# A change to a kernel

A Trainium2 kernel in Tile for eight cores. Each change is traced through the code before it is run; then its result is given, and at the end why.

## The inputs

From the reference program:

~~~python
kernel_name = 'mk_conv_preact_d2_conv_nhwc256_f8c1e7'
~~~

The reference program's inputs, by name, type and shape, before any split over the cores:

~~~text
x: bfloat16 [1, 128, 256, 256]
L0_conv_ln_w: bfloat16 [128, 256, 256]
L0_conv_ln_b: bfloat16 [128, 256, 256]
L0_conv_wq: bfloat16 [256, 128]
L0_conv_wk: bfloat16 [256, 128]
L0_conv_wv: bfloat16 [256, 128]
L0_conv_wb: bfloat16 [4, 128]
L0_conv_wg_w: bfloat16 [256, 128]
L0_conv_wg_b: bfloat16 [256]
L0_conv_wrep_w: bfloat16 [128, 256]
L0_conv_wrep_b: bfloat16 [128]
L1_conv_nonbatched_bias: bfloat16 [1, 8, 256, 256]
L1_conv_Wq: bfloat16 [256, 256]
L1_conv_Wk: bfloat16 [256, 256]
L1_conv_Wv: bfloat16 [256, 256]
L1_conv_Wg: bfloat16 [256, 256]
L1_conv_gating_bias: bfloat16 [256]
L1_conv_Wo: bfloat16 [256, 256]
L1_conv_bo: bfloat16 [256]
~~~

## The kernel

This version passes the check below. Parts that the changes do not touch are left out, as marked.

~~~python
import concourse.bass as bass
import concourse.tile as tile
from concourse import mybir
from concourse.libnrt import ArmIdentity
from concourse.masks import make_identity
from concourse.kernels.custom_comms.mesh import (
    tile_mesh_allgather_device,
    tile_mesh_alltoall_device,
)
from concourse.kernels.custom_comms.operand import get_peer_info
dt = mybir.dt
ACT = mybir.ActivationFunctionType
# ... lines 13 to 18 left out
BF, FH, F32, FR = dt.bfloat16, dt.float16, dt.float32, dt.float32r
GROUPS = [list(range(8))]
CORE3 = ("core_a", "core_b", "hbm")
ROWS = 32
CH = 16
# ... lines 24 to 29 left out
def kernel(tc, ins, outs):
    nc = tc.nc
    out = outs[0]
    PE, DVE, SC, POOL = nc.tensor, nc.vector, nc.scalar, nc.gpsimd
    stage = nc.dram_tensor("gather_stage", [8, CH, 256, 256], BF)
    with tc.sbuf_pool(name="const", bufs=1) as cp:
        id_b = cp.tile([128, 128], BF, name="id_b")
        id_h = cp.tile([128, 128], FH, name="id_h")
        ones_b = cp.tile([128, 128], BF, name="ones_b")
        ones_n = cp.tile([128, 128], BF, name="ones_n")
        POOL.memset(ones_n[:], 2.0**-18)
        DVE.memset(ones_b[:], 1.0)
        make_identity(nc, id_b[:])
        make_identity(nc, id_h[:])
        shift = cp.tile([128, 1], F32, name="shift")
        DVE.memset(shift[:], -20.0)
        w1 = {n: cp.tile([128, 2, 256], BF, name="w1_" + n) for n in ("q", "k", "v", "g", "o")}
# ... lines 47 to 53 stand in the diff
        gbr = cp.tile([128, 4], BF, name="gbr")
        blk = cp.tile([128, 128], F32, name="blk")
        blk3 = blk[:].rearrange("p (g e) -> p g e", e=8)
        POOL.memset(blk[:], 1.0 / 64.0)
        POOL.affine_select(out=blk3, in_=blk3, compare_op=ALU.is_ge, fill=0.0, base=0,
                           pattern=[[-8, 16], [0, 8]], channel_multiplier=1)
        POOL.affine_select(out=blk3, in_=blk3, compare_op=ALU.is_ge, fill=0.0, base=7,
                           pattern=[[8, 16], [0, 8]], channel_multiplier=-1)
        Mp = [cp.tile([128, 2, 4, 32], BF, name=f"Mp{a}") for a in range(4)]
# ... lines 63 to 68 stand in the diff
        flag = cp.tile([128, 1], mybir.dt.int32, name="flag")
        ones_f = cp.tile([128, 128], F32, name="ones_f")
        DVE.memset(ones_f[:], 1.0)
        with (
            tc.sbuf_pool(name="l0", bufs=1) as lp,
            tc.sbuf_pool(name="l0w", bufs=2) as wp,
            tc.psum_pool(name="ps0", bufs=1) as ps,
        ):
            def bank(shape, dtype=F32, name="m"):
                return ps.tile(shape, dtype, name=name, tag="m", bufs=4)
            def pair_bank(shape, name="S"):
                return ps.tile(shape, F32, name=name, tag="S", bufs=2)
            x = lp.tile([128, ROWS, 256], BF, name="x")
            lb = lp.tile([128, ROWS, 256], BF, name="lb", tag="B")
            with tc.manual_schedule(engines={mybir.EngineType.SP}):
# ... lines 84 to 94 left out
                for t in range(2):
                    rs = slice(16 * t, 16 * t + 16)
# ... lines 97 to 103 left out
                for t in range(16):
                    sq = wp.tile([128, 512], BF, name="sq", bufs=3)
                    xc = x[:, 2 * t : 2 * t + 2].rearrange("p r j -> p (r j)")
                    if t % 2:
                        SC.activation(sq[:], xc, ACT.Square)
# ... lines 109 to 113 left out
                for a in range(2):
                    DVE.tensor_reduce(
# ... lines 116 to 118 left out
                        ALU.add,
                    )
                stall = lp.tile([128, 8, 64], F32, name="stall", tag="ga")
                tile_mesh_allgather_device(tc, stall[:], st[:], "R p f -> S p R f", replica_groups=GROUPS)
                DVE.tensor_copy(lb[:, 16:24, :8], stall[:, :, :8])
                raw["wb"] = lp.tile([4, 128], BF, name="raw_wb")
                nc.sync.dma_start(raw["wb"][:], ins["L0_conv_wb"][:, :])
# ... lines 126 to 142 left out
            DVE.tensor_reduce(tot[:], stall[:].rearrange("p r f -> p f r"), AX.X, ALU.add)
# ... lines 144 to 150 left out
            DVE.tensor_tensor(var[:], ex2, var[:], ALU.subtract)
            DVE.tensor_scalar(u[:], var[:], 1e-5, None, ALU.add)
            DVE.reciprocal(ratio[:], u[:])
            DVE.tensor_tensor(ratio[:], ratio[:], var[:], ALU.mult)
            DVE.tensor_reduce(lnv[:], ratio[:], AX.X, ALU.add)
            DVE.tensor_scalar(lnv[:], lnv[:], 1.0 / 32.0, 1e-5, ALU.mult, ALU.add)
            SC.activation(u[:], u[:], ACT.Sqrt, scale=lnv[:])
# ... lines 158 to 164 left out
            pbias = [bank([128, ROWS, 4], name="pbias") for _ in range(2)]
            wrp = lp.tile([128, 4, 64], BF, name="wrp")
            def centre(g):
                js = slice(8 * g, 8 * g + 8)
                if g < 16:
                    SC.activation(
                        tn[:, :, js], x[:, :, js], ACT.Identity, bias=ma[:, g : g + 1], scale=u[:, g : g + 1]
                    )
                else:
                    DVE.tensor_scalar(
                        tn[:, :, js], x[:, :, js], mean[:, g : g + 1], u[:, g : g + 1], ALU.subtract, ALU.mult
                    )
            def affine(j0, j1, op):
                js = slice(j0, j1)
                if j0 >= 160:
                    if op == 0:
                        POOL.tensor_tensor(tn[:, :, js], tn[:, :, js], lw[:, :, js], ALU.mult)
                    else:
                        for rs in (slice(16, 32), slice(0, 16)):
                            POOL.tensor_tensor(xl3[:, rs, js], tn[:, rs, js], lb[:, rs, js], ALU.add)
                elif op == 0:
                    DVE.tensor_tensor(xl3[:, :, js], tn[:, :, js], lw[:, :, js], ALU.mult)
                else:
                    for rs in (slice(16, 32), slice(0, 16)):
                        DVE.tensor_tensor(xl3[:, rs, js], xl3[:, rs, js], lb[:, rs, js], ALU.add)
            def warm_up(j0):
                for t in range(4):
                    wb = bank([128, 512], name="warm1")
                    PE.matmul(wb[:], id_h[:], xl3[:, 8 * t : 8 * t + 8, j0 : j0 + 64], start=True, stop=True)
            def weights():
                for n, dst, sc in (("wq", wqT, 0.125), ("wk", wkT, 1.0), ("wv", wvT, 1.0), ("wg_w", wgT, 1.0)):
                    pt = bank([128, 256], BF)
                    for t in range(2):
                        PE.transpose(pt[:, t * 128 : t * 128 + 128], raw[n][:, t], id_b[:])
                    SC.activation(dst[:], pt[:], ACT.Copy, scale=sc)
            def weights_out():
                DVE.tensor_scalar(gb0h[:], gb0[:], 0.5, None, ALU.mult)
                DVE.tensor_copy(wrp[:], raw["wr"][:].rearrange("o (c h) -> o h c", h=4))
                pt = bank([128, 2, 128], BF)
                for t in range(2):
                    PE.transpose(pt[:, t], wrp[:, 2 * t : 2 * t + 2].rearrange("o h c -> o (h c)"), id_b[:])
                DVE.tensor_copy(wrT[:], pt[:])
# ... lines 207 to 211 left out
            def values(r, how):
# ... lines 213 to 225 left out
                else:
                    SC.copy(dst, src)
# ... lines 228 to 230 left out
            with tc.manual_schedule(engines=EVERY):
# ... lines 232 to 246 left out
                SC.activation(dummy[:], u[:, :2], ACT.Exp, scale=0.0)
                pt = bank([128, 4], BF)
                PE.transpose(pt[:], raw["wb"][:], id_b[:4, :4])
                SC.copy(wbT[:], pt[:])
# ... lines 251 to 253 left out
                pair_bias(1)
                vx = lp.tile([128, ROWS, 2, 4, 65], FH, name="vx", tag="V0")
                POOL.memset(vx[:, :, :, :, 64:65], 2.0)
                ball = lp.tile([128, 8, 256], FH, name="ball", tag="ga")
                tile_mesh_allgather_device(
                    tc, ball[:], bloc[:].rearrange("p t h r -> p (t h r)"), "R p f -> S p R f", replica_groups=GROUPS
# ... lines 260 to 282 stand in the diff
            )
            DVE.tensor_scalar(doubts[:, 1:2], top[:, 1:2], BIAS_MAX, None, ALU.is_gt)
            DVE.tensor_scalar(gb1[:], gbr[:, :2], 0.5, None, ALU.mult)
            DVE.tensor_copy(bo1[:], gbr[:, 2:])
            biasE = lp.tile([128, 4, 2, 256], BF, name="biasE")
            def expand(h):
                src = ball[:].rearrange("p R (t h r) -> p h t R r", t=2, h=4)[:, h]
# ... lines 290 to 308 stand in the diff
                if g == 0:
                    gts[rr] = wp.tile([128, 2, 512], FH, name="gT", bufs=6)
                pg = bank([128, 512], name="pg")
                PE.matmul(
                    pg[:], wgT[:, 128 * g : 128 * g + 128], xl[:, 512 * rr : 512 * rr + 512], start=True, stop=True
                )
                SC.activation(gts[rr][:, g], pg[:], ACT.Tanh, bias=gb0h[:, g : g + 1], scale=0.5)
            def project(rr, part):
# ... lines 317 to 325 left out
                if part:
                    SC.copy(dst[:, g], pq[:])
                else:
                    DVE.tensor_copy(dst[:, g], pq[:])
            def scores(u):
                r, g = u // 2, u % 2
                qT, kT, c0 = qs[r // 2], ks[r // 2], 256 * (r % 2)
                S = pair_bank([128, 2, 2, 256])
                for kt in range(2):
                    for b in range(2):
                        pp = slice(64 * b, 64 * b + 64)
                        PE.matmul(
                            S[:, b, kt],
                            kT[pp, g, c0 + 128 * kt : c0 + 128 * kt + 128],
                            qT[pp, g, c0 : c0 + 256],
# ... lines 341 to 343 left out
                Ps[u] = wp.tile([128, 2, 2, 256], BF, name="P", bufs=5)
                SC.activation(Ps[u][:], S[:], ACT.Exp)
# ... lines 346 to 377 left out
            def turn(r):
# ... lines 379 to 388 left out
                DVE.scalar_tensor_tensor(
                    ogs[r][:], gts[r // 2][:, :, 256 * (r % 2) : 256 * (r % 2) + 256], 1.0, oT[:], ALU.add, ALU.mult
                )
            def finish_row(r):
                og = ogs.pop(r)
                y = bank([128, 2, 128], name="y")
                for jt in range(2):
                    js = slice(128 * jt, 128 * jt + 128)
                    PE.matmul(y[:, jt], og[:, 0, js], wrT[:, 0], start=True, stop=False)
# ... lines 398 to 404 stand in the diff
                )
            ALL = {
                mybir.EngineType.PE, mybir.EngineType.Activation, mybir.EngineType.DVE, mybir.EngineType.Pool,
            }
            with tc.manual_schedule(engines=ALL):
                values(0, "two")
# ... lines 411 to 423 left out
                for g in range(2):
                    gate(1, g)
                scores(0)
                for h in (1, 0):
                    expand(h)
                scale(0)
# ... lines 430 to 436 stand in the diff
                        O = average(u - 2)
                    if (u + 1) // 4 + 1 < ROWS // 2:
                        project((u + 1) // 4 + 1, (u + 1) % 4)
                    if u % 4 in (0, 3) and u // 4 + 2 < ROWS // 2:
                        gate(u // 4 + 2, u % 4 // 2)
                    if 12 + 2 * u < ROWS:
                        values(12 + 2 * u, "act")
                        values(13 + 2 * u, "dve")
                    if 0 <= u - 2 < N0:
                        divide(u - 2, O)
                    if u % 2 == 0 and 0 <= u // 2 - 2 < ROWS:
# ... lines 448 to 472 stand in the diff
            tc.psum_pool(name="ps1", bufs=1) as ps,
        ):
            def bank(shape, dtype=F32, name="m"):
                return ps.tile(shape, dtype, name=name, tag="m", bufs=4)
            mvx = lp.tile([128, 5], F32, name="mvx")
            mv = mvx[:, :4].rearrange("p (a b) -> p a b", a=2)
# ... lines 479 to 484 stand in the diff
            mva = lp.tile([128, 8, 5], F32, name="mva")
            tile_mesh_allgather_device(
# ... lines 487 to 507 stand in the diff
            V = lp.tile([128, CH, 2, 8, 33], FH, name="V")
# ... lines 509 to 519 stand in the diff
                            ALU.mult,
                        )
            widen = lp.tile([128, 2, 128], FH, name="widen")
            offset = lp.tile([128, 2, 128], F32, name="offset")
            row = lp.tile([128, 256], F32, name="row")
            def residual():
                for jt in range(2):
                    POOL.tensor_scalar(widen[:, jt], id_h[:], sd[:, jt : jt + 1], None, ALU.mult)
                    POOL.tensor_scalar(
                        offset[:, jt], ones_f[:], gs[:, jt, 0:1], bo1[:, jt : jt + 1], ALU.mult, ALU.add
                    )
                    POOL.tensor_tensor(ident[:, jt], ones_f[:], id_h[:], ALU.mult)
            def residual_row():
# ... lines 533 to 537 left out
                SC.copy(row[:], pr[:])
            ident = lp.tile([128, 2, 128], F32, name="ident")
            with tc.collective(replica_groups=GROUPS, shared_outs=[stage[:]], sems=8, alternate_barrier_sems=True) as cc:
# ... lines 541 to 543 left out
                def check(h):
                    if h < 8:
                        DVE.tensor_reduce(
                            nbmax[:, h : h + 1],
                            raw1[:, h].rearrange("p t k -> p (t k)"),
                            AX.X,
                            ALU.max,
# ... lines 551 to 562 stand in the diff
                        yield arm, rank, arm.logical - rank
                def send(c, ot):
                    for arm, rank, base in arms():
                        if c == 0:
                            cc.wait_entry_barrier(synchronizes=[stage[:]])
                        if rank:
# ... lines 569 to 593 left out
                N1 = 4 * CH
# ... lines 595 to 597 left out
                def project(c2, part):
                    if part == 0:
                        qs[c2] = wp.tile([128, 2, 2, 256], FR, name="qT1", bufs=3)
                        ks[c2] = wp.tile([128, 2, 2, 256], FR, name="kT1", bufs=3)
                        gs_[c2] = wp.tile([128, 2, 2, 256], FH, name="gT1", bufs=3)
                    if part < 6:
# ... lines 604 to 606 left out
                        for jt in range(2):
                            PE.matmul(
                                pq[:],
                                w1[n][:, jt, 128 * e : 128 * e + 128],
                                xn[:, jt, 2 * c2 : 2 * c2 + 2].rearrange("p c i -> p (c i)"),
# ... lines 612 to 615 left out
                        if n == "q":
                            SC.activation(d, pq[:], ACT.Copy, scale=32.0**-0.5)
                        elif n == "k":
                            SC.copy(d, pq[:])
                        else:
                            SC.activation(d, pq[:], ACT.Tanh, bias=gb1[:, e : e + 1], scale=0.5)
                    else:
                        c = 2 * c2 + part - 6
                        pv = bank([128, 2, 256], name="pv")
                        for it in range(2):
                            for jt in range(2):
                                PE.matmul(
                                    pv[:, it],
                                    xn[:, jt, c, 128 * it : 128 * it + 128],
                                    w1["v"][:, jt],
# ... lines 631 to 633 left out
                        SC.copy(V[:, c, :, :, :32], pv[:].rearrange("p t (h d) -> p t h d", h=8))
                def scores(n1, n2):
# ... lines 636 to 638 left out
                    if two:
                        c, g, hp = where(n2)
                        for b in range(2):
                            S2[b] = ps.tile([128, 2, 256], F32, name="S2", tag="S2", bufs=2)
                            if b + hp == 0:
                                PE.matmul(S2[b][:], id_b[:], nbT[:, 4 * g + 2 * hp + b], start=True, stop=False)
                        Ms = Mss[n2 // 2]
                        for b in range(2):
                            pp = slice(32 * (2 * hp + b), 32 * (2 * hp + b) + 32)
# ... lines 648 to 655 left out
                    if one:
                        for b in range(2):
                            S1[b] = ps.tile([128, 2, 256], F32, name="S1", tag="S1", bufs=2)
                    for t in range(2):
                        if one:
                            c, g, hp = where(n1)
                            for b in range(2):
                                pp = slice(32 * (2 * hp + b), 32 * (2 * hp + b) + 32)
# ... lines 664 to 671 left out
                        if two:
                            c, g, hp = where(n2)
                            for b in range(2):
                                pp = slice(32 * (2 * hp + b), 32 * (2 * hp + b) + 32)
# ... lines 676 to 683 left out
                    if two:
                        P = Ps[n2] = wp.tile([128, 2, 2, 256], BF, name="P1", bufs=5)
                        SC.activation(P[:, 1], S2[1][:], ACT.Exp)
                        POOL.tensor_tensor(P[:, 1], P[:, 1], nbT[:, 4 * g + 2 * hp + 1], ALU.mult)
                        SC.activation(P[:, 0], S2[0][:], ACT.Exp)
                    if one:
                        c, g, hp = where(n1)
                        m = Mp[(n1 // 2) % 4]
                        for b in range(2):
                            DVE.tensor_reduce(m[:, :, 2 * hp + b, 0], S1[b][:], AX.X, ALU.max, negate=True)
                def scale(n):
                    c, g, hp = where(n)
                    if hp:
                        POOL.tensor_tensor(Ps[n][:, 0], Ps[n][:, 0], nbT[:, 4 * g + 2], ALU.mult)
                def turn_max(G):
                    MT = bank([128, 256], BF, name="MT")
                    m = Mp[G % 4]
                    for qt in range(2):
                        PE.transpose(
                            MT[:, 128 * qt : 128 * qt + 128], m[:, qt].rearrange("p h e -> p (h e)"), id_b[:]
                        )
                    Mss[G] = wp.tile([128, 256], BF, name="Ms")
                    SC.activation(Mss[G][:], MT[:], ACT.Copy, bias=20.0 / 32)
# ... lines 707 to 738 left out
                def turn(c):
# ... lines 740 to 747 left out
                    DVE.scalar_tensor_tensor(ogs[c][:], gs_[c // 2][:, :, c % 2], 1.0, oT[:], ALU.add, ALU.mult)
                def finish_channel(c):
                    og = ogs.pop(c)
                    ot = wp.tile([128, 2, 256], BF, name="ot", bufs=3)
                    y = bank([128, 2, 256], name="y")
                    for it in range(2):
                        isl = slice(128 * it, 128 * it + 128)
                        PE.matmul(y[:, it], og[:, 0, isl], w1["o"][:, 0], start=True, stop=False)
                        PE.matmul(y[:, it], og[:, 1, isl], w1["o"][:, 1], start=False, stop=False)
                        for jt in range(2):
                            PE.matmul(
                                y[:, it, 128 * jt : 128 * jt + 128],
                                xn[:, jt, c, isl],
                                widen[:, jt],
                                start=False,
                                stop=jt == 1,
                            )
# ... lines 765 to 772 stand in the diff
                    project(0, 0)
                    project(0, 2)
                    normalise(2, 4)
                    for n in range(-4, N1 + 4):
                        if n == -2:
                            turn_max(0)
                        scores(n + 4, n + 1)
                        if n % 2 == 0 and 1 <= n // 2 + 1 < 2 * CH:
                            turn_max(n // 2 + 1)
                        for k in pieces.get(n, ()):
                            if k // 8 < CH // 2:
                                project(k // 8, k % 8)
                        if n == -2:
                            normalise(4, 8)
                        if n == 1:
# ... lines 788 to 794 stand in the diff
                            average(n - 1)
                        if 0 <= c < CH and n % 4 == 1:
                            turn(c)
                        if 0 <= n - 1 < N1:
                            divide(n - 1)
                        if 0 <= c < CH and n % 4 == 3:
# ... lines 801 to 803 left out
                        if n % 4 == 0 and 1 <= c < CH and block_of[c] != block_of[c - 1]:
                            collect(block_of[c - 1])
                    collect(7)
        doubtful = nc.values_load(flag[0:1, 0:1], min_val=0, max_val=1)
    with tc.If(doubtful > 0):
        exact(tc, ins, out)
def exact(tc, ins, out):
    nc = tc.nc
    PE, DVE, SC, POOL = nc.tensor, nc.vector, nc.scalar, nc.gpsimd
    stage = nc.dram_tensor("gather_exact", [8, 8, 128, 1024], BF)
    with tc.sbuf_pool(name="x_const", bufs=1) as cp:
        id_b = cp.tile([128, 128], BF, name="id_b")
        id_h = cp.tile([128, 128], FH, name="id_h")
        ones_b = cp.tile([128, 128], BF, name="ones_b")
        make_identity(nc, id_b[:])
        make_identity(nc, id_h[:])
        DVE.memset(ones_b[:], 1.0)
        w1 = {n: cp.tile([128, 2, 256], BF, name="w1_" + n) for n in ("q", "k", "v", "g", "o")}
        Mp = [cp.tile([128, 2, 4, 32], BF, name=f"Mp{a}") for a in range(4)]
        for m in Mp:
            POOL.memset(m[:], 0.0)
        gb1 = cp.tile([128, 2], F32, name="gb1")
        bo1 = cp.tile([128, 256], BF, name="bo1")
        x1 = cp.tile([128, 8, 2, CH, ROWS], FH, name="x1")
        bn2 = cp.tile([128, 2, 8, 6], F32, name="bn2")
        with (
            tc.sbuf_pool(name="x_l0", bufs=1) as lp,
            tc.sbuf_pool(name="x_l0w", bufs=2) as wp,
            tc.psum_pool(name="x_ps0", bufs=1) as ps,
        ):
            def bank(shape, dtype=F32, name="m"):
                return ps.tile(shape, dtype, name=name, tag="m", bufs=4)
            def pair_bank(shape, name="S"):
                return ps.tile(shape, F32, name=name, tag="S", bufs=2)
# ... lines 838 to 850 left out
            raw["wb"] = lp.tile([4, 128], BF, name="raw_wb")
            nc.scalar.dma_start(raw["wb"][:], ins["L0_conv_wb"][:, :])
# ... lines 853 to 860 left out
            for n, dst, sc in (("wq", wqT, 0.125), ("wk", wkT, 1.0), ("wv", wvT, 1.0), ("wg_w", wgT, 1.0)):
                pt = bank([128, 256], BF)
                for t in range(2):
                    PE.transpose(pt[:, t * 128 : t * 128 + 128], raw[n][:, t], id_b[:])
                DVE.tensor_scalar(dst[:], pt[:], sc, None, ALU.mult)
            pt = bank([128, 4], BF)
            PE.transpose(pt[:], raw["wb"][:], id_b[:4, :4])
            DVE.tensor_copy(wbT[:], pt[:])
            pt = bank([128, 2, 128], BF)
            wrp = lp.tile([128, 4, 64], BF, name="wrp")
            DVE.tensor_copy(wrp[:], raw["wr"][:].rearrange("o (c h) -> o h c", h=4))
            for t in range(2):
                PE.transpose(pt[:, t], wrp[:, 2 * t : 2 * t + 2].rearrange("o h c -> o (h c)"), id_b[:])
            DVE.tensor_copy(wrT[:], pt[:])
            acc = [bank([128, 512], name=f"acc{a}") for a in range(2)]
            for t in range(16):
                sq = wp.tile([128, 512], BF, name="sq")
                xc = x[:, 2 * t : 2 * t + 2].rearrange("p r j -> p (r j)")
                SC.activation(sq[:], xc, ACT.Square)
# ... lines 880 to 882 left out
            for a in range(2):
                DVE.tensor_reduce(
# ... lines 885 to 887 left out
                    ALU.add,
                )
            stall = lp.tile([128, 8, 64], F32, name="stall", tag="ga")
            tile_mesh_allgather_device(tc, stall[:], st[:], "R p f -> S p R f", replica_groups=GROUPS)
            tot = lp.tile([128, 64], F32, name="tot")
            DVE.tensor_reduce(tot[:], stall[:].rearrange("p r f -> p f r"), AX.X, ALU.add)
# ... lines 894 to 900 left out
            DVE.tensor_tensor(var[:], ex2, var[:], ALU.subtract)
            DVE.tensor_scalar(u[:], var[:], 1e-5, None, ALU.add)
            DVE.reciprocal(ratio[:], u[:])
            DVE.tensor_tensor(ratio[:], ratio[:], var[:], ALU.mult)
            DVE.tensor_reduce(lnv[:], ratio[:], AX.X, ALU.add)
            DVE.tensor_scalar(lnv[:], lnv[:], 1.0 / 32.0, 1e-5, ALU.mult, ALU.add)
            SC.activation(u[:], u[:], ACT.Sqrt, scale=lnv[:])
# ... lines 908 to 919 left out
            for t in range(8):
                r = slice(4 * t, 4 * t + 4)
# ... lines 922 to 928 left out
                POOL.tensor_tensor(t1[:], x[:, r], mb, ALU.subtract)
# ... lines 930 to 932 left out
                DVE.tensor_tensor(xs.rearrange("p (r j) -> p r j", j=256), t1[:], lb[:], ALU.add)
# ... lines 934 to 937 left out
                for s in range(4):
# ... lines 939 to 943 left out
                    SC.copy(vx[:, k : k + 2, :, :64], pv[:].rearrange("p q (h c) -> p q h c", h=4))
                for s in range(2):
                    cs = slice(1024 * t + 512 * s, 1024 * t + 512 * s + 512)
                    for g in range(2):
                        pg = bank([128, 512])
                        PE.matmul(pg[:], wgT[:, 128 * g : 128 * g + 128], xl[:, cs], start=True, stop=True)
                        SC.activation(gT[:, g, cs], pg[:], ACT.Tanh, bias=gb0h[:, g : g + 1], scale=0.5)
# ... lines 951 to 955 left out
            tile_mesh_allgather_device(
                tc, ball[:], bloc[:].rearrange("p t h r -> p (t h r)"), "R p f -> S p R f", replica_groups=GROUPS
# ... lines 958 to 965 left out
            for h in range(4):
                pt = bank([128, 2, 256], FH, name="bt")
                for qt in range(2):
                    for kt in range(2):
                        PE.transpose(
                            pt[:, qt, 128 * kt : 128 * kt + 128], biasT[:, h, kt, 128 * qt : 128 * qt + 128], id_h[:]
                        )
                DVE.tensor_copy(biasN[:, h], pt[:])
            for rr in range(ROWS // 2):
                qT = wp.tile([128, 2, 512], FR, name="qT")
                kT = wp.tile([128, 2, 512], FR, name="kT")
                cs = slice(512 * rr, 512 * rr + 512)
# ... lines 978 to 982 left out
                for r2 in range(2):
# ... lines 984 to 986 left out
                    for h in range(4):
                        pp = slice(64 * (h % 2), 64 * (h % 2) + 64)
                        S = bank([128, 2, 256], name="S1")
                        PE.matmul(S[:], id_h[:], biasN[:, h], start=True, stop=False)
                        for qt in range(2):
                            PE.matmul(
                                S[:, qt],
# ... lines 994 to 998 left out
                        DVE.tensor_reduce(m[:, :, h, 0], S[:], AX.X, ALU.max, negate=True)
                    MT = bank([128, 256], BF, name="MT")
                    for qt in range(2):
                        PE.transpose(
                            MT[:, 128 * qt : 128 * qt + 128], m[:, qt].rearrange("p h e -> p (h e)"), id_b[:]
                        )
                    Ms = wp.tile([128, 256], BF, name="Ms0")
                    SC.copy(Ms[:], MT[:])
                    for g in range(2):
                        S = pair_bank([128, 2, 2, 256])
                        for b in range(2):
                            PE.matmul(
                                S[:, b], id_h[:], biasT[:, 2 * g + b], start=True, stop=False
                            )
                        for b in range(2):
                            pp = slice(32 * (2 * g + b), 32 * (2 * g + b) + 32)
                            PE.matmul(
                                S[:, b],
# ... lines 1017 to 1022 left out
                        for kt in range(2):
                            for b in range(2):
                                pp = slice(64 * b, 64 * b + 64)
                                PE.matmul(
                                    S[:, b, kt],
# ... lines 1028 to 1032 left out
                        P = wp.tile([128, 2, 2, 256], BF, name="P", bufs=3)
                        SC.activation(P[:], S[:], ACT.Exp)
# ... lines 1035 to 1064 left out
                    DVE.scalar_tensor_tensor(
                        og[:], gT[:, :, 256 * r : 256 * r + 256], 1.0, oT[:], ALU.add, ALU.mult
                    )
                    y = bank([128, 2, 128], name="y")
                    for jt in range(2):
                        js = slice(128 * jt, 128 * jt + 128)
                        PE.matmul(y[:, jt], og[:, 0, js], wrT[:, 0], start=True, stop=False)
                        PE.matmul(y[:, jt], og[:, 1, js], wrT[:, 1], start=False, stop=False)
                        PE.matmul(y[:, jt], x[:, r, js], id_b[:], start=False, stop=True)
                    for jt in range(2):
                        DVE.tensor_tensor(x1[:, :, jt, :, r], y[:, jt].rearrange("p (s c) -> p s c", s=8),
                                          rb0[:].rearrange("p (s c) -> p s c", s=8), ALU.add)
                if rr % 2 == 1:
                    q = rr // 2
                    for jt in range(2):
                        DVE.bn_stats(
                            bn2[:, jt, q], x1[:, :, jt, :, 4 * q : 4 * q + 4]
                        )
        with (
            tc.sbuf_pool(name="x_l1", bufs=1) as lp,
            tc.sbuf_pool(name="x_l1w", bufs=2) as wp,
            tc.psum_pool(name="x_ps1", bufs=1) as ps,
        ):
            def bank(shape, dtype=F32, name="m"):
                return ps.tile(shape, dtype, name=name, tag="m", bufs=4)
            def pair_bank(shape, name="S"):
                return ps.tile(shape, F32, name=name, tag="S", bufs=2)
            nbT = lp.tile([128, 8, 2, 256], BF, name="nbT")
            nbN = lp.tile([128, 8, 2, 256], BF, name="nbN")
            for n, key in (("q", "Wq"), ("k", "Wk"), ("v", "Wv"), ("g", "Wg"), ("o", "Wo")):
                rw = wp.tile([128, 2, 256], BF, name="rw")
                nc.sync.dma_start(rw[:], ins["L1_conv_" + key][:, :].rearrange("(t p) c -> p t c", p=128))
                pt = bank([128, 2, 2, 128], BF)
                for jt in range(2):
                    for t in range(2):
                        PE.transpose(pt[:, jt, t], rw[:, t, 128 * jt : 128 * jt + 128], id_b[:])
                DVE.tensor_copy(w1[n][:], pt[:].rearrange("p j t e -> p j (t e)"))
            for h in range(8):
                rn = nbN[:, h]
                nc.sync.dma_start(rn, ins["L1_conv_nonbatched_bias"][0, h].rearrange("(t p) k -> p t k", p=128))
                pt = bank([128, 2, 256], BF)
                for kt in range(2):
                    for t in range(2):
                        PE.transpose(
                            pt[:, kt, 128 * t : 128 * t + 128], rn[:, t, 128 * kt : 128 * kt + 128], id_b[:]
                        )
                DVE.tensor_copy(nbT[:, h], pt[:])
# ... lines 1112 to 1124 left out
            for jt in range(2):
                DVE.bn_aggr(mv[:, jt], bn2[:, jt].rearrange("p q s -> p (q s)"))
            DVE.tensor_tensor(tmp[:], mv[:, :, 0], mv[:, :, 0], ALU.mult)
            DVE.tensor_tensor(mv[:, :, 1], mv[:, :, 1], tmp[:], ALU.add)
            mva = lp.tile([128, 8, 4], F32, name="mva")
            tile_mesh_allgather_device(
                tc, mva[:], mv[:].rearrange("p a b -> p (a b)"), "R p f -> S p R f", replica_groups=GROUPS
            )
            X = lp.tile([128, 8, 2, CH, ROWS], FH, name="X")
            tile_mesh_alltoall_device(
                tc,
                X[:].rearrange("p s j c i -> p s (j c i)"),
                x1[:].rearrange("p s j c i -> p s (j c i)"),
# ... lines 1138 to 1140 left out
            DVE.tensor_reduce(ms[:], mva[:].rearrange("p r f -> p f r"), AX.X, ALU.add)
            pst = bank([128, 2, 2])
            PE.matmul(pst[:].rearrange("p a b -> p (a b)"), blk[:], ms[:], start=True, stop=True)
            gs = lp.tile([128, 2, 2], F32, name="gs")
            DVE.tensor_copy(gs[:], pst[:])
            rj = lp.tile([128, 2], F32, name="rj")
            DVE.tensor_tensor(rj[:], gs[:, :, 0], gs[:, :, 0], ALU.mult)
            DVE.tensor_tensor(rj[:], gs[:, :, 1], rj[:], ALU.subtract)
            DVE.tensor_scalar(rj[:], rj[:], 1e-5, None, ALU.add)
            SC.activation(rj[:], rj[:], ACT.Sqrt)
            DVE.reciprocal(rj[:], rj[:])
            xn = lp.tile([128, 2, CH, 256], FH, name="xn")
            for jt in range(2):
                for c in range(CH):
                    DVE.tensor_scalar(
                        xn[:, jt, c].rearrange("p (s i) -> p s i", s=8),
                        X[:, :, jt, c],
                        gs[:, jt, 0:1],
                        rj[:, jt : jt + 1],
                        ALU.subtract,
                        ALU.mult,
                    )
            Xr = lp.tile([128, 2, CH, 256], FH, name="Xr")
            for c in range(CH):
                for jt in range(2):
                    POOL.tensor_copy(Xr[:, jt, c].rearrange("p (s i) -> p s i", s=8), X[:, :, jt, c])
            V = lp.tile([128, CH, 2, 8, 33], FH, name="V")
            POOL.memset(V[:, :, :, :, 32:33], 1.0)
            with tc.collective(replica_groups=GROUPS, shared_outs=[stage[:]], sems=8, alternate_barrier_sems=True) as cc:
                pas = {a.logical: a.pa for a in (ArmIdentity(k, n=128) for k in range(128))}
                def exchange(q, ot):
                    for arm in tc.SwitchCoreId([mybir.EngineType.Pool, mybir.EngineType.SP], n=128):
# ... lines 1173 to 1185 left out
                        else:
# ... lines 1187 to 1192 left out
                            if q >= 1:
# ... lines 1194 to 1198 left out
                                for j in range(1, 8):
                                    c0 = CH * j + 2 * (q - 1)
                                    nc.sync.dma_start(
                                        out[0, c0 : c0 + 2].rearrange("c (t p) j -> p c t j", p=128),
                                        stage[j, q - 1].rearrange("p (c t j) -> p c t j", c=2, t=2),
                                    )
                for c2 in range(CH // 2):
# ... lines 1206 to 1208 left out
                    for n, dst in (("q", qT), ("k", kT), ("g", gT1)):
                        for e in range(2):
                            pq = bank([128, 512])
                            for jt in range(2):
                                PE.matmul(
                                    pq[:],
                                    w1[n][:, jt, 128 * e : 128 * e + 128],
                                    xn[:, jt, 2 * c2 : 2 * c2 + 2].rearrange("p c i -> p (c i)"),
# ... lines 1217 to 1222 left out
                            elif n == "k":
                                SC.copy(d, pq[:])
                            else:
                                SC.activation(d, pq[:], ACT.Tanh, bias=gb1[:, e : e + 1], scale=0.5)
                    ot = wp.tile([128, 2, 2, 256], BF, name="ot")
                    for cc2 in range(2):
                        c = 2 * c2 + cc2
                        pv = bank([128, 2, 256])
                        for it in range(2):
                            for jt in range(2):
                                PE.matmul(
                                    pv[:, it],
                                    xn[:, jt, c, 128 * it : 128 * it + 128],
                                    w1["v"][:, jt],
# ... lines 1237 to 1239 left out
                        SC.copy(V[:, c, :, :, :32], pv[:].rearrange("p t (h d) -> p t h d", h=8))
                        o = wp.tile([128, 2, 256], FH, name="o1")
                        for g in range(2):
                            m = Mp[(2 * c + g) % 4]
                            for hp in range(2):
                                S = pair_bank([128, 2, 2, 256])
                                for b in range(2):
                                    PE.matmul(S[:, b], id_b[:], nbN[:, 4 * g + 2 * hp + b], start=True, stop=False)
                                for qt in range(2):
                                    for b in range(2):
                                        pp = slice(32 * (2 * hp + b), 32 * (2 * hp + b) + 32)
                                        PE.matmul(
                                            S[:, b, qt],
# ... lines 1253 to 1258 left out
                                DVE.tensor_reduce(
                                    m[:, :, 2 * hp : 2 * hp + 2, 0].rearrange("p q h -> p h q"),
                                    S[:],
                                    AX.X,
# ... lines 1263 to 1266 left out
                            for qt in range(2):
                                PE.transpose(
                                    MT[:, 128 * qt : 128 * qt + 128],
                                    m[:, qt].rearrange("p h e -> p (h e)"),
                                    id_b[:],
                                )
                            Ms = wp.tile([128, 256], BF, name="Ms")
                            SC.copy(Ms[:], MT[:])
                            O = bank([128, 2, 4, 33], name="O")
                            for hp in range(2):
                                S = pair_bank([128, 2, 2, 256])
                                for b in range(2):
                                    PE.matmul(S[:, b], id_b[:], nbT[:, 4 * g + 2 * hp + b], start=True, stop=False)
                                for b in range(2):
                                    pp = slice(32 * (2 * hp + b), 32 * (2 * hp + b) + 32)
                                    PE.matmul(
                                        S[:, b],
# ... lines 1284 to 1288 left out
                                for kt in range(2):
                                    for b in range(2):
                                        pp = slice(32 * (2 * hp + b), 32 * (2 * hp + b) + 32)
                                        PE.matmul(
                                            S[:, b, kt],
# ... lines 1294 to 1298 left out
                                P = wp.tile([128, 2, 2, 256], BF, name="P1", bufs=3)
                                SC.activation(P[:], S[:], ACT.Exp)
# ... lines 1301 to 1327 left out
                        DVE.scalar_tensor_tensor(og[:], gT1[:, :, cc2], 1.0, oT[:], ALU.add, ALU.mult)
                        y = bank([128, 2, 256], name="y")
                        for it in range(2):
                            isl = slice(128 * it, 128 * it + 128)
                            PE.matmul(y[:, it], og[:, 0, isl], w1["o"][:, 0], start=True, stop=False)
                            PE.matmul(y[:, it], og[:, 1, isl], w1["o"][:, 1], start=False, stop=False)
# ... lines 1334 to 1341 left out
                        DVE.tensor_tensor(
                            ot[:, cc2], y[:], bo1[:].unsqueeze(1).to_broadcast([128, 2, 256]), ALU.add
# ... lines 1344 to 1346 left out
~~~

## The check

Each version is built for the chip and then run in the instruction-level simulator with its race detector on. The run must end, and the outputs must be finite and agree with the reference within bounds. A version can fail by a data race, a semaphore race, a deadlock, NaN or inf, wrong values, a read of memory that it has not written, or a refusal by the build. The simulator fills memory that was never written with NaN and refuses most reads of bytes that still belong to an earlier tile. Tile gives a tile its slot at its first write; tiles of one tag take their slots in the order in which the code first writes them, while other ready work may be reordered; a deadlock over slots is found when the kernel is built.

## Change 1, to the kernel above

~~~diff
--- before.py
+++ after.py
@@ -47,7 +47,7 @@
         nbT = cp.tile([128, 8, 2, 256], BF, name="nbT")
         gb1 = cp.tile([128, 2], F32, name="gb1")
         bo1 = cp.tile([128, 2], F32, name="bo1")
-        bn2 = cp.tile([128, 2, 8, 6], F32, name="bn2")
+        bn2 = cp.tile([128, 2, 9, 6], F32, name="bn2")
         recs = cp.tile([128, 2 * ROWS, 4], F32, name="recs")
         lw = cp.tile([128, ROWS, 256], BF, name="lw", tag="A")
         raw1 = cp.tile([128, 13, 2, 256], BF, name="raw1")
@@ -63,6 +63,8 @@
         for m in Mp:
             POOL.memset(m[:], 0.0)
         dummy = cp.tile([128, 2], F32, name="dummy")
+        eps = cp.tile([128, 1], F32, name="eps")
+        DVE.memset(eps[:], 1e-5)
         rmax = cp.tile([128, 2], F32, name="rmax")
         nbmax = cp.tile([128, 9], F32, name="nbmax")
         doubts = cp.tile([128, 4], F32, name="doubts")
@@ -260,23 +262,23 @@
                 )
             def prepare(k):
                 if k < 5:
-                    pt = bank([128, 2, 2, 128], BF)
+                    pt = ps.tile([128, 2, 2, 2, 2, 128], BF, name="pw", tag="S", bufs=2)[:, 0, 0]
                     for jt in range(2):
                         for t in range(2):
                             PE.transpose(pt[:, jt, t], raw1[:, 8 + k, t, 128 * jt : 128 * jt + 128], id_b[:])
-                    SC.copy(w1["qkvgo"[k]][:], pt[:].rearrange("p j t e -> p j (t e)"))
+                    SC.copy(w1["qkvgo"[k]][:], pt.rearrange("p j t e -> p j (t e)"))
                 elif k < 13:
                     h = k - 5
-                    pt = bank([128, 2, 256], BF)
+                    pt = ps.tile([128, 4, 2, 256], BF, name="pn", tag="S", bufs=2)[:, 0]
                     for kt in range(2):
                         for t in range(2):
                             PE.transpose(
                                 pt[:, kt, 128 * t : 128 * t + 128], raw1[:, h, t, 128 * kt : 128 * kt + 128], id_b[:]
                             )
                     if h % 4:
-                        SC.activation(nbT[:, h], pt[:], ACT.Exp)
+                        SC.activation(nbT[:, h], pt, ACT.Exp)
                     else:
-                        SC.copy(nbT[:, h], pt[:])
+                        SC.copy(nbT[:, h], pt)
             top = lp.tile([128, 2], F32, name="top")
             DVE.tensor_reduce(
                 top[:, 1:2], bloc[:].rearrange("p t h r -> p (t h r)"), AX.X, ALU.max, apply_absolute_value=True
@@ -290,19 +292,22 @@
                 SC.activation(
                     biasE[:, h].rearrange("p t (R r) -> p t R r", R=8), src, ACT.Exp, bias=shift[:]
                 )
-            x1 = cp.tile([128, 2, 8, 2, CH, 16], FH, name="x1", tag="A")
+            x1s = [
+                cp.tile([128, 8, 2, CH, 28], FH, name="x1a", tag="A"),
+                cp.tile([128, 8, 2, CH, 4], FH, name="x1b"),
+            ]
             N0 = 2 * ROWS
             qs, ks, gts, Ps, os_, ogs = {}, {}, {}, {}, {}, {}
             qk = lp.tile([128, 2, 2, 2, 512], FR, name="qk", tag="B")
             Xs = []
             def swap(h):
-                if h == 0:
-                    Xs.append(cp.tile([128, 2, 8, 2, CH, 16], FH, name="X", tag="X"))
-                X = Xs[0]
+                n = (28, 4)[h]
+                X = cp.tile([128, 8, 2, CH, n], FH, name=f"X{h}")
+                Xs.append(X)
                 tile_mesh_alltoall_device(
                     tc,
-                    X[:, h].rearrange("p s j c i -> p s (j c i)"),
-                    x1[:, h].rearrange("p s j c i -> p s (j c i)"),
+                    X[:].rearrange("p s j c i -> p s (j c i)"),
+                    x1s[h][:].rearrange("p s j c i -> p s (j c i)"),
                     replica_groups=GROUPS,
                 )
             def gate(rr, g):
@@ -398,7 +403,7 @@
                     PE.matmul(y[:, jt], og[:, 1, js], wrT[:, 1], start=False, stop=False)
                     PE.matmul(y[:, jt], x[:, r, js], id_b[:], start=False, stop=True)
                 DVE.tensor_tensor(
-                    x1[:, r // 16, :, :, :, r % 16].rearrange("p s t c -> p t s c"),
+                    x1s[r // 28][:, :, :, :, r % 28].rearrange("p s t c -> p t s c"),
                     y[:].rearrange("p t (s c) -> p t s c", s=8),
                     rb0[:].rearrange("p (s c) -> p s c", s=8).unsqueeze(1).to_broadcast([128, 2, 8, 16]),
                     ALU.add,
@@ -430,7 +435,7 @@
                 for h in (3, 2):
                     expand(h)
                 project(1, 0)
-                for u in range(N0 + 6):
+                for u in range(N0 + 5):
                     if u + 1 < N0:
                         scores(u + 1)
                     if 0 <= u - 2 < N0:
@@ -448,25 +453,27 @@
                         turn(u // 2 - 2)
                     if u % 2 == 1 and 0 <= (u - 5) // 2 < ROWS:
                         finish_row((u - 5) // 2)
-                        if (u - 5) // 2 == 15:
+                        if (u - 5) // 2 == 27:
                             swap(0)
-                    r = (u - 5) // 2
-                    if r >= 3 and r % 4 == 3:
-                        jt, h, r0 = (u - 5) % 2, r // 16, r % 16 - 3
-                        DVE.bn_stats(bn2[:, jt, r // 4], x1[:, h, :, jt, :, r0 : r0 + 4])
+                    r, jt = (u - 5) // 2, (u - 5) % 2
+                    if 3 <= r < 28 and r % 4 == 3:
+                        DVE.bn_stats(bn2[:, jt, r // 4], x1s[0][:, :, jt, :, r - 3 : r + 1])
+                    if r == 30:
+                        DVE.bn_stats(bn2[:, jt, 7], x1s[1][:, :, jt, :, 0:3])
                     if u + 1 < N0:
                         scale(u + 1)
+                    if N0 - 1 <= u < N0 + 2:
+                        for k in range(5 * (u - N0 + 1), min(5 * (u - N0 + 2), 13)):
+                            prepare(k)
                     if u == N0 + 2:
                         rall = recs[:].rearrange("p u b -> p (u b)")
                         DVE.tensor_reduce(rmax[:, 0:1], rall, AX.X, ALU.max)
                         DVE.tensor_reduce(rmax[:, 1:2], rall, AX.X, ALU.min)
                         DVE.tensor_scalar(doubts[:, 2:3], rmax[:, 0:1], REC_MAX, None, ALU.is_gt)
                         DVE.tensor_scalar(doubts[:, 3:4], rmax[:, 1:2], REC_MIN, None, ALU.is_lt)
-                    if u >= N0:
-                        for k in range(2 * (u - N0), min(2 * (u - N0) + 2, 6)):
-                            prepare(k)
-                for k in range(6, 13):
-                    prepare(k)
+                for _ in range(3):
+                    wb = bank([128, 512], name="warm2")
+                    PE.matmul(wb[:], id_b[:], nbT[:, 0], start=True, stop=True)
         with (
             tc.sbuf_pool(name="l1", bufs=1) as lp,
             tc.sbuf_pool(name="l1w", bufs=2) as wp,
@@ -479,6 +486,8 @@
             DVE.tensor_reduce(mvx[:, 4:5], doubts[:, 1:4], AX.X, ALU.add)
             tmp = lp.tile([128, 2], F32, name="tmp")
             for jt in range(2):
+                DVE.bn_stats(bn2[:, jt, 8], x1s[1][:, :, jt, :, 3:4])
+            for jt in range(2):
                 DVE.bn_aggr(mv[:, jt], bn2[:, jt].rearrange("p q s -> p (q s)"))
             DVE.tensor_tensor(tmp[:], mv[:, :, 0], mv[:, :, 0], ALU.mult)
             DVE.tensor_tensor(mv[:, :, 1], mv[:, :, 1], tmp[:], ALU.add)
@@ -487,21 +496,19 @@
                 tc, mva[:], mvx[:], "R p f -> S p R f", replica_groups=GROUPS
             )
             swap(1)
-            X = Xs[0]
             ms = lp.tile([128, 5], F32, name="ms")
             DVE.tensor_reduce(ms[:], mva[:].rearrange("p r f -> p f r"), AX.X, ALU.add)
             pst = bank([128, 2, 2])
             PE.matmul(pst[:].rearrange("p a b -> p (a b)"), blk[:], ms[:, :4], start=True, stop=True)
             gs = lp.tile([128, 2, 2], F32, name="gs")
+            rj = lp.tile([128, 2], F32, name="rj")
+            DVE.scalar_tensor_tensor(rj[:], pst[:, :, 0], -1.0, pst[:, :, 0], ALU.mult, ALU.mult)
             DVE.tensor_copy(gs[:], pst[:])
-            rj = lp.tile([128, 2], F32, name="rj")
-            DVE.tensor_tensor(rj[:], gs[:, :, 0], gs[:, :, 0], ALU.mult)
-            DVE.tensor_tensor(rj[:], gs[:, :, 1], rj[:], ALU.subtract)
-            DVE.tensor_scalar(rj[:], rj[:], 1e-5, None, ALU.add)
-            for _ in range(8):
+            DVE.tensor_tensor(rj[:], pst[:, :, 1], rj[:], ALU.add)
+            for _ in range(12):
                 wb = bank([128, 512], name="warm3")
                 PE.matmul(wb[:], id_b[:], nbT[:, 0], start=True, stop=True)
-            SC.activation(rj[:], rj[:], ACT.Sqrt)
+            SC.activation(rj[:], rj[:], ACT.Sqrt, bias=eps[:])
             SC.activation(dummy[:], rj[:], ACT.Exp, scale=0.0)
             sd, rj = rj, lp.tile([128, 2], F32, name="rj2")
             DVE.reciprocal(rj[:], sd[:])
@@ -509,11 +516,11 @@
             POOL.memset(V[:, :, :, :, 32:33], 2.0)
             xn = lp.tile([128, 2, CH, 256], FH, name="xn")
             def normalise(c0, c1):
-                for jt in range(2):
-                    for h in range(2):
+                for h, rows in ((0, slice(0, 28)), (1, slice(28, 32))):
+                    for jt in range(2):
                         DVE.tensor_scalar(
-                            xn[:, jt, c0:c1].rearrange("p c (s h i) -> p h s c i", s=8, h=2)[:, h],
-                            X[:, h, :, jt, c0:c1],
+                            xn[:, jt, c0:c1].rearrange("p c (s i) -> p s c i", s=8)[:, :, :, rows],
+                            Xs[h][:, :, jt, c0:c1],
                             gs[:, jt, 0:1],
                             rj[:, jt : jt + 1],
                             ALU.subtract,
@@ -551,12 +558,14 @@
                             apply_absolute_value=True,
                         )
                         return
-                    pf = bank([128, 1], name="pf")
+                    if h == 9:
+                        pf = bank([128, 1], name="pf")
+                        PE.matmul(pf[:], ones_f[:], doubts[:, 0:1], start=True, stop=True)
+                        DVE.tensor_scalar(flag[:], pf[:], 0.0, None, ALU.is_gt)
+                        return
                     DVE.tensor_reduce(nbmax[:, 8:9], nbmax[:, :8], AX.X, ALU.max)
                     DVE.tensor_scalar(doubts[:, 0:1], nbmax[:, 8:9], NB_MAX, None, ALU.is_gt)
                     DVE.tensor_tensor(doubts[:, 0:1], doubts[:, 0:1], ms[:, 4:5], ALU.add)
-                    PE.matmul(pf[:], ones_f[:], doubts[:, 0:1], start=True, stop=True)
-                    DVE.tensor_scalar(flag[:], pf[:], 0.0, None, ALU.is_gt)
                 def arms():
                     for arm in tc.SwitchCoreId([mybir.EngineType.Pool], n=128):
                         rank = arm.logical % 8
@@ -765,8 +774,8 @@
                     DVE.tensor_tensor(ot[:], y[:], row[:].unsqueeze(1).to_broadcast([128, 2, 256]), ALU.add)
                     send(c, ot)
                 pieces = {n: [(n + 12) // 8 * 8 + (n + 4) % 8] for n in range(4, N1)}
-                pieces.update({-4: [1, 3], -3: [4, 5], -2: [6, 7]})
-                pieces.update({n: [8 + 2 * (n + 1), 9 + 2 * (n + 1)] for n in range(-1, 3)})
+                pieces.update({-4: [1], -3: [3], -2: [6, 4], -1: [5, 7]})
+                pieces.update({n: [8 + 2 * n, 9 + 2 * n] for n in range(4)})
                 with tc.manual_schedule(engines=ALL):
                     normalise(0, 2)
                     residual()
@@ -788,7 +797,7 @@
                             residual_row()
                         if n == 2:
                             normalise(8, 16)
-                        if n % 4 == 2 and 0 <= n // 4 - 2 < 9:
+                        if n % 4 == 2 and 0 <= n // 4 - 2 < 10:
                             check(n // 4 - 2)
                         c = n // 4 - 1
                         if 0 <= n - 1 < N1:
~~~

### Trace

1. Hunks in order.
 - `bn2` grows from 8 to 9 records per `jt`.
 - `eps` [128,1] is new, with a DVE memset.
 - `prepare` moves from tag `m` to tag `S`, with 4 KiB shapes.
 - `x1` splits into `x1a` (28 rows, tag `A`) and `x1b` (4 rows); `X` splits into `X0` and `X1`, dropping tag `X`.
 - `finish_row` indexes `x1s[r // 28]`.
 - The loop becomes `range(N0 + 5)`; `swap(0)` moves to row 27; the `bn_stats` groups and the `prepare` placement change; three `warm2` matmuls are added.
 - In the l1 block, a ninth `bn_stats` is added, the variance chain is rewritten on `pst`, and Sqrt takes a bias.
 - `normalise` splits rows 28/4.
 - `check` gains h == 9, `pieces` is rescheduled, and the check range becomes 10.

2. Is every `bn2` record written before `bn_aggr`? `r = (u - 5) // 2`. At u=11, r=3, jt=0, rows 0..3 go to record 0; u=12 does jt=1. At u=59 and 60, r=27, so record 6 covers rows 24..27. At u=65 and 66, r=30, and record 7 takes `0:3` of `x1s[1]`, rows 28..30. Row 30 is finished earlier in trip u=65. Record 8 takes `3:4`, row 31, which is finished at u=67. Element counts are 7*512 + 384 + 128 = 4096, equal to the former 8*512. `bn_aggr` now reads 54 floats. The records are of unequal size; whether aggregation weights by each record's count is not stated by the Trainium skill. The six-float record has room for counts, but this point stays a small risk.

3. Does `range(N0 + 5)`, ending at u=68, cut anything? The last `turn` is u=66 (row 31), the last `finish_row` is u=67, and the reduction at u=66 remains. The dropped u=69 has r=32 and no work. Nothing is lost.

4. Row indexing: r=27 gives `x1s[0]` slot 27; r=28 gives `x1s[1]` slot 0; r=31 gives slot 3. `swap(0)` runs at u=59 directly after `finish_row(27)`, so all 28 slots are written. `swap(1)` stands after the loop, with all four slots of `x1b` written. The flattened widths are 2*16*28 = 896 and 2*16*4 = 128, the same on source and destination.

5. Could `X0` and `X1` fall into one slot of the `bufs=1` pool, since both are assigned to a variable `X`? `Mp` is built by one expression with `name=f"Mp{a}"` and its four tiles live together in the same pool. Names therefore separate slots, and the two do not wait on each other.

6. Space. `x1a` is 14336 bytes in a slot that `lw` sizes at 16384. `x1b` adds 2048, `bn2` 48, and `eps` one small tile. `X0` plus `X1` are 16384, equal to the old `X`. If an unseen tile shared tag `X`, the pool grows by up to a further 16 KiB. The lines that would show this are left out, and no total can be formed.

7. `prepare` in tag `S`: 2*2*2*2*128 bf16 is 4096 bytes, and 4*2*256 bf16 is 4096 bytes, equal to the `S` tiles of 2*2*256 fp32. `[:, 0, 0]` leaves [128,2,2,128] and `[:, 0]` leaves [128,2,256], each 1024 bytes inside the first bank. The first call is at u=63, while the last `scores(63)` is issued at u=62. The k ranges are 0..4, 5..9 and 10..12, so all 13 run. Slots alternate: the k=2 transposes need the copy of k=0, and that copy needs only the k=0 transposes. No cycle forms.

8. `warm2` reads `nbT[:, 0]`, written by `prepare(5)` at u=64 under that name. [128,2,256] gives 512 columns, one fp32 bank. Nobody reads the result, so no consumer is left waiting.

9. Variance chain. Lines: `PE.matmul(pst[:]..., blk[:], ms[:, :4], ...)`, then `DVE.scalar_tensor_tensor(rj[:], pst[:, :, 0], -1.0, pst[:, :, 0], ALU.mult, ALU.mult)`. `pst` comes from `bank`, hence from `ps.tile` in `tc.psum_pool`. Are both tensor inputs legal? The first is `pst[:, :, 0]` in PSUM; the second is `pst[:, :, 0]` in PSUM again. The scalar is an immediate. The Trainium skill's PSUM page says a VectorE instruction may take at most one tensor input from PSUM; with two, trn2 reads the second as zeros and reports no error. The listed exceptions are pointer scalars and the match pairs, and neither is this instruction. The old chain squared `gs`, the SBUF copy, so the diff creates the breach. The replacement reads `pst` one instruction before `DVE.tensor_copy(gs[:], pst[:])`.

10. What follows from step 9? If the builder tests operand memories, it refuses the instruction. If not, and the zero read is modelled, `rj` holds E[x²] instead of the variance, an error that depends on the group mean squared. If the simulator reads both operands plainly, the value is -mean² and the following add gives the variance. The page settles that the operand pair is not allowed; it does not say which tool enforces it.

11. The rest of that chain: `DVE.tensor_tensor(rj[:], pst[:, :, 1], rj[:], ALU.add)` has one PSUM input. `ACT.Sqrt, bias=eps[:]` replaces the removed add of 1e-5; `eps` is [128,1] F32, memset at the start. `sd` remains sqrt(var + 1e-5).

12. `normalise`: "p c (s i) -> p s c i" with s=8 gives i=32, and rows 0..27 and 28..31 match `Xs[0]` and `Xs[1]` in shape [128,8,c,28] and [128,8,c,4]. All 32 positions are written per s.

13. `pieces`: parts 0 and 2 are issued before the loop; part 1 at n=-4, 3 at -3, 6 and 4 at -2, 5 and 7 at -1. The lines that map a part to `n` and `e` are left out, but the prelude fits q then k per half. Channel 0's second half is first scored at n=-2, after parts 1 and 3. `average(n - 1)` starts at n=1, after part 6; `turn(0)` is at n=5, after 4 and 5. Parts 8..15 run at n=0..3; channel 2 is first scored at n=4. At n=4 the general formula gives 16, so no part is skipped.

14. `check`: h=8 at n=42 fills `doubts[:, 0:1]`; h=9 at n=46 does the matmul and writes `flag`. The loop runs to n=67, so `flag` is written before `values_load`.

15. Weighing. Indices, slots and schedule hold. One access breaks a printed hardware rule on every schedule: the `scalar_tensor_tensor` with two PSUM tensor inputs. Being an illegal operand, it is met first by a build check, ahead of any numeric result. Extra SBUF use from untagging `X` would end in a build refusal too. The opposing possibilities are that nothing checks the pair, leaving either correct values or a small variance error. The forecast is a refusal by the build over that instruction.

Verdict before the run: the build refuses it (chance of passing: 31 in 100).

### Result

The version was refused by the build.

~~~text
AssertionError: scalar_tensor_tensor: in0 and in1 cannot both be in PSUM; an instruction reads at most one non-scalar input from PSUM (copy one to SBUF first)
~~~

## Trying a fix

Step 9 found it: in0 and in1 of the refused scalar_tensor_tensor are both pst[:, :, 0], in PSUM, which the change's new line caused. The repair copies pst to gs first and squares gs in SBUF; the later add keeps its single PSUM input.

~~~diff
--- before.py
+++ after.py
@@ -503,6 +503,6 @@
             gs = lp.tile([128, 2, 2], F32, name="gs")
             rj = lp.tile([128, 2], F32, name="rj")
-            DVE.scalar_tensor_tensor(rj[:], pst[:, :, 0], -1.0, pst[:, :, 0], ALU.mult, ALU.mult)
             DVE.tensor_copy(gs[:], pst[:])
+            DVE.scalar_tensor_tensor(rj[:], gs[:, :, 0], -1.0, gs[:, :, 0], ALU.mult, ALU.mult)
             DVE.tensor_tensor(rj[:], pst[:, :, 1], rj[:], ALU.add)
             for _ in range(12):
~~~

Both tensor inputs now lie in SBUF, written by the copy just before, so the refusal goes and rj still becomes E[x²] minus the squared mean. No tile or byte is added. What remains is what the refusal hid: the SBUF total once X0 and X1 leave tag X, the unequal bn_stats records and the 28/4 exchanges. These mostly recount well, so a pass is likelier than not. Chance of passing: 80 in 100.

The patched version passed the check.

The run confirms that the operand pair was the fault and that the whole version then passes, though not on a chip, where the patched version was not run. The patch cures the fault for the check. It gives up only squaring `pst` ahead of the copy: `gs` is again filled first. Replacing `in1` alone by `gs[:, :, 0]`, after the copy, would likewise leave one PSUM input. The unequal `bn_stats` records and the 28/4 exchanges passed only together, none of them tested alone.

## Why change 1 failed

A VectorE instruction may take at most one tensor input from PSUM, and reading the same slice twice still counts as two. The PSUM page of the Trainium skill gives the limit, and the builder asserts it. Before the change the square read `gs[:, :, 0]` twice, from the SBUF copy made by `DVE.tensor_copy(gs[:], pst[:])`, and so kept within it.

On a chip. The build refuses this version, so no program exists and nothing reaches a chip.

The trace in hindsight. The forecast was right, and by the real cause. Step 9 holds and decides the case; step 10 left open only which tool enforces the limit, and the message settles that.

Step 2's doubt about unequal record sizes and step 6's about tag `X` rested on unknown behaviour or left-out lines. The patched version keeps both changes and passes, so neither fails the check. Step 13 also rested partly on unseen lines.

To carry over. When a change makes a VectorE instruction read a matmul result directly instead of its SBUF copy, trace each tensor input to its pool: two inputs from PSUM are refused, even when they are the same slice.
